# A change to a kernel

A Trainium2 kernel in raw Bass. Each change is traced through the code before it is run; then its result is given, and at the end why.

## The inputs

The reference program's inputs, by name, type and shape:

~~~text
L0_attn_x: float32 [2, 1024, 128]
L0_attn_Wq: float32 [128, 128]
L0_attn_Wk: float32 [128, 128]
L0_attn_Wv: float32 [128, 128]
L0_attn_Wbeta: float32 [128, 32]
L0_attn_bbeta: float32 [32]
L0_attn_Wo: float32 [128, 128]
L0_attn_bo: float32 [128]
L0_attn_ln_gamma: float32 [128]
L0_attn_ln_beta: float32 [128]
L0_ffn_router_w: float32 [8, 128]
L0_ffn_w1: float32 [8, 128, 512]
L0_ffn_w2: float32 [8, 512, 128]
L0_c: float32 [2, 128]
L0_wmod: float32 [128, 768]
~~~

## The kernel

This version passes the check below. Parts that the changes do not touch are left out, as marked.

~~~python
import numpy as np
import concourse.bass as bass
from concourse import mybir
from contextlib import ExitStack
F32 = mybir.dt.float32
BF16 = mybir.dt.bfloat16
U32 = mybir.dt.uint32
ALU = mybir.AluOpType
ACT = mybir.ActivationFunctionType
AX = mybir.AxisListType
P = 128
B, S, DM = 2, 1024, 128
H, DH, C = 16, 8, 2
HC = H * C
ROPE_HALF = DH // 2
NE, FF = 8, 512
TOPK = 2
NTOK = B * S
PAIRS = NTOK * TOPK
CAP = int(1.25 * PAIRS / NE) + 1
LN_EPS = 1e-5
DEN_EPS = 1e-6
TG = 4
GPB = S // (TG * P)
GROUPS = B * GPB
BLK = 32
BPT = P // BLK
SUB = 8
NSUB = BLK // SUB
HG = 4
NHG = H // HG
E1 = DH + 1
HALF = H // 2
SW = HALF * E1
HP = BLK // (C * DH)
PW = HP * E1
NB = TG * BPT
GT = TG * P
RW = DM + 2
CM = CAP - 1
CT = CM // P
ARENA = 24064
ROWS = 12 * 512
CH = (CT + 1) // 2 * P
NHALF = [(0, CH), (CH, CAP - CH)]
FT = FF // P
# ... lines 47 to 53 left out
NCONST = _at
WALL = 3 * DM + HC
ROWV = 3 * DM + HC
def constants():
# ... lines 58 to 82 left out
    tab = lambda f: np.tile(f(ang).astype(np.float32).reshape(S // P, P, ROPE_HALF).transpose(1, 0, 2).reshape(P, -1), (1, B))
# ... lines 84 to 90 left out
OUT_ORDER = list(range(GROUPS))
POOL_OUT = OUT_ORDER[1::4]
VECTOR_OUT = [g for g in OUT_ORDER if g not in POOL_OUT]
class Event:
    def __init__(self, sem, per, ahead):
        self.sem, self.per, self.ahead = sem, per, per if ahead else 0
    def now(self, step, k=None):
        return step * self.per + (self.ahead + (self.per if k is None else k))
    def before(self, step, k=None):
        assert self.ahead
        return step * self.per + (self.per if k is None else k)
class Part:
    def __init__(self, g, step, lo, hi, banks):
        self.g, self.step, self.lo, self.hi = g, step, lo, hi
        self.n = hi - lo
        self.tiles = range(lo, hi)
        self.T_y, self.T_o, self.T_n, self.T_l, self.T_h = banks
        self.stats = 2 * (2 * lo + 1) if lo else 0
def program(nc, x_d, wall_d, wo_d, rows_d, rwt_d, w1_d, w2_d, ct_d, wmod_d, const_d, bo_d, out_d):
    x_v = x_d.rearrange("b (g t p) c -> (b g) p t c", t=TG, p=P)
    out_v = out_d.rearrange("b (g t p) c -> (b g) p t c", t=TG, p=P)
    disp_d = nc.dram_tensor("dispatched", [ROWS, RW], F32, kind="Internal").ap()
    pair_d = nc.dram_tensor("pair_out", [PAIRS, DM], F32, kind="Internal").ap()
    pair_v = pair_d.rearrange("(g t p k) c -> g p t (k c)", t=TG, p=P, k=TOPK)
    def w1_v(e):
        return w1_d[bass.ds(e, 1), :, :].rearrange("e p f -> p (e f)")
    def w2_v(e):
        return w2_d[bass.ds(e, 1), :, :].rearrange("e (f p) h -> p (e f) h", p=P)
    ctx = ExitStack()
    with ctx:
        def sb(name, shape, dt=F32):
            return ctx.enter_context(nc.sbuf_tensor(name, shape, dt))
        def sem(name):
            return ctx.enter_context(nc.semaphore(name))
        ahead_of = {"dve": [], "act": [], "pe": [], "pool": [], "sp": []}
        def event(name, per, ahead=None):
            e = Event(sem(name), per, ahead)
            if ahead:
                ahead_of[ahead].append(e)
            return e
        const = sb("const", [P, NCONST])
        K = {n: const[:, s] for n, s in COL.items()}
# ... lines 133 to 156 left out
        def carver():
            at = [0]
            def carve(*shape):
                n = int(np.prod(shape))
                v = arena[:, at[0]:at[0] + n]
                at[0] += n
                assert at[0] <= ARENA
                names = "abcd"[:len(shape)]
                return v.rearrange(f"p ({' '.join(names)}) -> p {' '.join(names)}", **dict(zip(names, shape)))
            return carve
        carve = carver()
        X = sb("X", [P, GROUPS, TG * DM])
# ... lines 169 to 203 left out
        kT = sb("kT", [P, GT])
# ... lines 205 to 255 left out
        ps = ctx.enter_context(nc.psum_tensor("ps", [P, 8, 512], F32))
# ... lines 257 to 319 left out
        fqx_done = event("fqx_done", 1)
        kT_done = event("kT_done", 1)
        fkT_done = event("fkT_done", 1)
        qiT_done = event("qiT_done", 2)
        sd_group = event("sd_head_groups", NHG * TG, "pe")
# ... lines 325 to 381 left out
        def made(n, a):
            return 2 * (n - 1) + a + 1
        def whole(g):
            return Part(g, g, 0, TG, (T6, T7, T4, T4, T5))
        half_a = Part(GROUPS - 1, GROUPS - 1, 0, TG // 2, (T4, T5, T4, T4, T5))
        half_b = Part(GROUPS - 1, GROUPS, TG // 2, TG, (T6, T7, T6, T6, T7))
        def rope_table(name, g):
            v = K[name].rearrange("p (g t d) -> p g t d", g=GROUPS, t=TG)[:, bass.ds(g, 1), :, :]
            return v.rearrange("p g t d -> p (g t) d").unsqueeze(2).to_broadcast([P, TG, 2 * H, ROPE_HALF])
        def row_bank(u, a):
            return ps[:, 4 + (u * CT + a) % 4, :]
        def output_gate(g):
            return gate_b[:].rearrange("p b g c -> p (b g) c")[:, g:g + 1, :].to_broadcast([P, TG, DM])
        block = ctx.enter_context(nc.Block())
        def apart(eng):
            eng.sem_inc(s_apart, 1)
        def start_ahead(eng, who):
            for e in ahead_of[who]:
                eng.sem_inc(e.sem, e.ahead)
# ... lines 401 to 427 left out
            def slots(e):
                return disp_d[bass.ds(e * CAP, CM), :].rearrange("(p a) c -> p (a c)", a=CT)
# ... lines 430 to 432 left out
            def next_slots(u, i):
                sp.wait_ge(bT_ps[u].sem, bT_ps[u].now(i))
                sp.wait_ge(meta_done[u].sem, meta_done[u].now(i))
                sp.dma_start(xb[:, u, :, :].rearrange("p a c -> p (a c)"), slots(i * 2 + (u + 2))).then_inc(xb_in[u].sem, 16)
            def outs_gone(u, i):
                sp.wait_ge(osc[u].sem, osc[u].now(i))
                sp.sem_inc(outs_left[u].sem, 1)
# ... lines 440 to 467 left out
        def _(pool):
# ... lines 469 to 475 left out
            def inv_std(p, n):
                pool.wait_ge(stats_b.sem, stats_b.now(p.g, p.stats + (n + 1) * (2 * p.n + 1)))
                g_.tensor_tensor(rstd[:, 0, p.lo:p.hi], ve[:, 0, p.lo:p.hi], half_neg[:, 0, p.lo:p.hi], ALU.pow).then_inc(rstd_done.sem, 1)
            def gated_rows(p):
                pool.wait_ge(row_done.sem, row_done.now(p.step, 1))
                g_.tensor_tensor(gh[:, p.lo:p.hi], row[:, p.lo:p.hi, 0, 0:DM], group_table(gate_b, p.g, p.n), ALU.mult).then_inc(gh_done.sem, 1)
# ... lines 482 to 492 left out
            def group_table(v, g, tiles=TG):
                return v[:].rearrange("p b g c -> p (b g) c")[:, bass.ds(g, 1), :].to_broadcast([P, tiles, DM])
            def rows_of(v, g):
                return v[:, bass.ds(g, 1), :].rearrange("p g (t c) -> p (g t) c", c=DM)
            def rope_products(g):
                pool.wait_ge(raw_done.sem, raw_done.now(g))
                uv = raw[:, :, 0:2 * DM].rearrange("p t (h r d) -> p t h r d", r=2, d=ROPE_HALF)
                g_.tensor_tensor(m3[:], uv[:, :, :, 0, :], rope_table("sin", g), ALU.mult).then_inc(rope_b.sem, 1)
                g_.tensor_tensor(m4[:], uv[:, :, :, 1, :], rope_table("cos", g), ALU.mult).then_inc(rope_b.sem, 1)
            def residual_bias(g):
                pool.wait_ge(n1_done.sem, n1_done.now(g))
                pool.wait_ge(s_tables, 3)
                x_ = rows_of(X, g)
                g_.tensor_tensor(x_, x_, group_table(attn_b, g), ALU.add).then_inc(xb_done.sem, 1)
            def query_factors(g):
                pool.wait_ge(ex_done.sem, ex_done.now(g))
                g_.tensor_tensor(fq[:], ex[:, 0:TG * HC].unsqueeze(2).to_broadcast([P, TG * HC, NSUB]),
                                 K["qmask"].unsqueeze(1).to_broadcast([P, TG * HC, NSUB]), ALU.mult).then_inc(fq_done.sem, 1)
            def keys_decayed(g):
                pool.wait_ge(phi_done.sem, phi_done.now(g))
                for t in range(TG):
                    f = ex[:, (2 * TG + t) * HC:(2 * TG + t + 1) * HC].rearrange("p (h c) -> p h c", c=C)
                    g_.tensor_tensor(ks[:, t], phi[:, t, H:2 * H, :].unsqueeze(2).to_broadcast([P, H, C, DH]),
                                     f.unsqueeze(3).to_broadcast([P, H, C, DH]), ALU.mult).then_inc(ks_done.sem, 1)
            def mask_scores(g, t):
                pool.wait_ge(s_copied.sem, s_copied.now(g, t + 1))
                if t >= 2:
                    pool.wait_ge(w_done.sem, w_done.now(g, t - 1))
                else:
                    pool.wait_ge(w_done.sem, w_done.before(g, TG - 1 + t))
                g_.tensor_tensor(s_mk[:, t % 2], s_sb[:, t % 2].rearrange("p a (h t) -> p (a h) t", t=BLK),
                                 K["causal"].unsqueeze(1).to_broadcast([P, H, BLK]), ALU.mult).then_inc(s_masked.sem, 1)
            def mask_states(g, t):
                pool.wait_ge(st_done.sem, st_done.now(g, made(BPT * t + BPT - 1, 1)))
                if t >= 2:
                    pool.wait_ge(att_ps.sem, att_ps.now(g, t - 1))
                else:
                    pool.wait_ge(att_ps.sem, att_ps.before(g, TG - 1 + t))
                pairs = [P, BPT * 2, SW // PW, PW]
                g_.tensor_tensor(sbd[:, t % 2].rearrange("p j a (h w) -> p (j a) h w", w=PW),
                                 state[:, BPT * t:BPT * (t + 1)].rearrange("p j a w -> p (j a) w").unsqueeze(2).to_broadcast(pairs),
                                 K["smask"].rearrange("p (h w) -> p h w", w=PW).unsqueeze(1).to_broadcast(pairs), ALU.mult).then_inc(sbd_done.sem, 1)
            def pool_body(g, more):
                n = g + 1
                mask_scores(g, 2)
                mask_states(g, 2)
                if more:
                    rope_products(n)
                mask_scores(g, 3)
                mask_states(g, 3)
                if more:
                    query_factors(n)
                    residual_bias(n)
                    pool.wait_ge(u_ps.sem, u_ps.now(g))
                    keys_decayed(n)
                if more:
                    inv_std(whole(g), 0)
                    mask_scores(n, 0)
                    inv_std(whole(g), 1)
                    mask_states(n, 0)
                    mask_scores(n, 1)
                    gated_rows(whole(g))
                    mask_states(n, 1)
                    dispatch(whole(g))
                else:
                    inv_std(half_a, 0)
                    inv_std(half_a, 1)
                    inv_std(half_b, 0)
                    inv_std(half_b, 1)
                    dispatch(half_a)
                    dispatch(half_b)
                    gated_rows(half_a)
                    gated_rows(half_b)
            for n, at in enumerate((slice(1, 2), slice(2, GROUPS + 1))):
                pool.wait_ge(stats_a.sem, stats_a.now(0 if n == 0 else GROUPS - 1))
                g_.tensor_tensor(rstd[:, at], ve[:, at], half_neg[:, at], ALU.pow).then_inc(s_rstd, 1)
            pool.wait_ge(s_const, 16)
            rope_products(0)
            query_factors(0)
            keys_decayed(0)
            mask_scores(0, 0)
            mask_states(0, 0)
            mask_scores(0, 1)
            mask_states(0, 1)
            residual_bias(0)
            with pool.Fori(0, GROUPS - 1) as g:
                pool_body(g, True)
            pool_body(GROUPS - 1, False)
            with pool.Fori(0, NE // 2) as i:
                for u in range(2):
                    for a in range(CT):
                        pool.wait_ge(r_done[u].sem, r_done[u].now(i, a + 1))
                        apart(pool)
                        pool.indirect_dma_start(pair_d, bass.IndirectOffsetOnAxis(ap=meta[:, u, a, 0:1].bitcast(U32), axis=0),
                                                orow[:, u, a, :], None, bounds_check=PAIRS - 1, oob_is_err=False).then_inc(osc[u].sem, 16)
            pool.wait_ge(s_lastR, 2)
            pool.indirect_dma_start(pair_d, bass.IndirectOffsetOnAxis(ap=lastx[:, DM:DM + 1].bitcast(U32), axis=0),
                                    lastR[:], None, bounds_check=PAIRS - 1, oob_is_err=False).then_inc(s_lastS, 16)
            for n, g in enumerate(POOL_OUT):
                pool.wait_ge(s_yb[g], 16)
                g_.tensor_tensor(ys[:, g], yb[:, g, :, 0, :], yb[:, g, :, 1, :], ALU.add).then_inc(s_pys, 1)
                pool.wait_ge(s_pys, n + 1)
                g_.tensor_tensor(ys[:, g], ys[:, g], output_gate(g), ALU.mult).then_inc(s_pyg, 1)
                pool.wait_ge(s_pyg, n + 1)
                g_.tensor_tensor(yo[:, g].rearrange("p t c -> p (t c)"), ys[:, g].rearrange("p t c -> p (t c)"), X[:, g], ALU.add).then_inc(s_pyo, 1)
        @block.scalar
        def _(act):
            a_ = nc.scalar
            act.preload_act_table_set("natural_log_exp_and_others")
            start_ahead(act, "act")
            act.wait_ge(s_cs, 1)
            a_.activation(c_e[:], c_s[:], ACT.Exp, scale=-1.0).then_inc(s_ce, 1)
            def layer_input(g):
                act.wait_ge(n1T.sem, n1T.now(g))
                act.wait_ge(s_modc_sb, 3)
                a_.activation(hT[:], T4, ACT.Identity, bias=modc[:, 0, bass.ds(g, 1)], scale=modc[:, 1, bass.ds(g, 1)]).then_inc(hT_done.sem, 1)
            def projections(g):
                for t in range(TG):
                    act.wait_ge(proj.sem, proj.now(g, t + 1))
                    a_.copy(raw[:, t, :], ps[:, 5 - t % 2, 0:WALL]).then_inc(raw_done.sem, 1)
            def softplus(g):
                act.wait_ge(zclamp.sem, zclamp.now(g))
                a_.activation(ze[:], zl[:], ACT.Exp, scale=-1.0).then_inc(zexp.sem, 1)
                act.wait_ge(zexp.sem, zexp.now(g))
                a_.activation(zn[:], ze[:], ACT.Ln, bias=1.0).then_inc(zln.sem, 1)
            def factors(g):
                act.wait_ge(expo_ps.sem, expo_ps.now(g))
                for i in range(NSUB):
                    f = a_.activation(fk[:].rearrange("p t h i -> p (t h) i")[:, :, i], T5[:, i * TG * HC:(i + 1) * TG * HC],
                                      ACT.Exp, bias=K["kbias"][:, i:i + 1])
                f.then_inc(fk_done.sem, 1)
                a_.activation(ex[:], T4[:, 0:3 * TG * HC + TG * 2 * BPT], ACT.Exp, scale=-1.0).then_inc(ex_done.sem, 1)
            def feature_exp(g):
                act.wait_ge(rmin_done.sem, rmin_done.now(g))
                a_.activation(rexp[:], rmin[:], ACT.Exp).then_inc(rexp_done.sem, 1)
            def query_factors_T(g):
                act.wait_ge(tfq.sem, tfq.now(g))
                for j in range(HG):
                    f = a_.mul(fqx[:, :, :, j, :].rearrange("p t b s -> p (t b) s"),
                               T5.rearrange("p (n s) -> p n s", s=BLK), K["hmask"][:, j:j + 1])
                f.then_inc(fqx_done.sem, 1)
            def keys_T(g):
                act.wait_ge(tk.sem, tk.now(g))
                a_.copy(kT[:], T4).then_inc(kT_done.sem, 1)
            def values(g):
                act.wait_ge(s_dms, 1)
                act.wait_ge(raw_done.sem, raw_done.now(g))
                a_.copy(v1[:, :, :, 0:DH], raw[:, :, 2 * DM:3 * DM].rearrange("p t (h d) -> p t h d", d=DH)).then_inc(v1_done.sem, 1)
                act.wait_ge(v1_done.sem, v1_done.now(g))
                for j in range(BPT):
                    a_.mul(vx[:, :, j, :], v1[:].rearrange("p t h e -> p t (h e)"), K["blk"][:, j:j + 1]).then_inc(vx_done.sem, 1)
            def queries_T(g):
                for a, bank in enumerate((T4, T5)):
                    act.wait_ge(tqi.sem, tqi.now(g, a + 1))
                    a_.copy(qiT[:, a, :], bank).then_inc(qiT_done.sem, 1)
            def copy_scores(g, t):
                act.wait_ge(sd_group.sem, sd_group.now(g, NHG * (t + 1)))
                if t >= 2:
                    act.wait_ge(s_masked.sem, s_masked.now(g, t - 1))
                else:
                    act.wait_ge(s_masked.sem, s_masked.before(g, TG - 1 + t))
                a_.copy(s_sb[:, t % 2], S_ps).then_inc(s_copied.sem, 1)
            def output_T(p):
                act.wait_ge(yT_ps.sem, yT_ps.now(p.step))
                a_.copy(yT[:, p.lo * P:p.hi * P], p.T_y[:, p.lo * P:p.hi * P]).then_inc(yT_done.sem, 1)
            def second_input(p):
                act.wait_ge(n2T.sem, n2T.now(p.step))
                at = bass.ds(p.g, 1)
                a_.activation(h2T[:, p.lo * P:p.hi * P], p.T_n[:, p.lo * P:p.hi * P], ACT.Identity, bias=modc[:, 2, at], scale=modc[:, 3, at]).then_inc(h2T_done.sem, 1)
            def pair_rows(p):
                act.wait_ge(h2_ps.sem, h2_ps.now(p.step))
                act.wait_ge(rows_left.sem, rows_left.before(p.g))
                for k in range(TOPK):
                    a_.copy(row[:, p.lo:p.hi, k, 0:DM], p.T_h.rearrange("p (t c) -> p t c", c=DM)[:, p.lo:p.hi]).then_inc(row_done.sem, 1)
            def gap(p):
                act.wait_ge(dl_done.sem, dl_done.now(p.step))
                a_.activation(de[:, p.lo:p.hi], dl[:, p.lo:p.hi], ACT.Exp).then_inc(de_done.sem, 1)
            def act_body(g, more):
                n = g + 1
                act.wait_ge(o_ps.sem, o_ps.before(g))
                act.wait_ge(hT_done.sem, hT_done.now(g))
                a_.activation(h_keep[:], hT[:], ACT.Identity, bias=bo_col[:], scale=1.0).then_inc(keep_done.sem, 1)
                if more:
                    act.wait_ge(keep_done.sem, keep_done.now(g))
                    layer_input(n)
                copy_scores(g, 2)
                if more:
                    projections(n)
                    softplus(n)
                copy_scores(g, 3)
                if more:
                    factors(n)
                    feature_exp(n)
                    query_factors_T(n)
                    keys_T(n)
                    act.wait_ge(att_ps.sem, att_ps.now(g))
                    values(n)
                if more:
                    output_T(whole(g))
                    queries_T(n)
                    copy_scores(n, 0)
                    second_input(whole(g))
                    copy_scores(n, 1)
                    pair_rows(whole(g))
                    gap(whole(g))
                else:
                    output_T(half_a)
                    second_input(half_a)
                    output_T(half_b)
                    pair_rows(half_a)
                    gap(half_a)
                    second_input(half_b)
                    pair_rows(half_b)
                    gap(half_b)
            act.wait_ge(s_bo, 16)
            layer_input(0)
            projections(0)
            softplus(0)
            act.wait_ge(s_const, 16)
            factors(0)
            feature_exp(0)
            query_factors_T(0)
            keys_T(0)
            values(0)
            queries_T(0)
            copy_scores(0, 0)
            copy_scores(0, 1)
            with act.Fori(0, GROUPS - 1) as g:
                act_body(g, True)
            act_body(GROUPS - 1, False)
            act.preload_act_table(ACT.Silu)
            with act.Fori(0, NE // 2) as i:
                for u in range(2):
                    for f in range(FT):
                        for n, (c0, cn) in enumerate(NHALF):
                            k = 2 * f + n
                            act.wait_ge(up_ps[u].sem, up_ps[u].now(i, k + 1))
                            if k == 0:
                                act.wait_ge(r_ps[u].sem, r_ps[u].before(i))
                            a_.activation(hid[:, u, f, c0:c0 + cn], ps[:, k % 4, 0:cn], ACT.Silu).then_inc(hid_done[u].sem, 1)
        @block.vector
        def _(dve):
            v_ = nc.vector
            v_.memset(fill[:], 0.0).then_inc(s_fillms, 1)
            v_.memset(zero[:], 0.0).then_inc(s_fillms, 1)
            dve.wait_ge(s_fillms, 2)
            v_.memset(fill[:, :, DM:DM + 1], 1e9).then_inc(s_fillms, 1)
            v_.memset(v1[:, :, :, DH:E1], 1.0).then_inc(s_dms, 1)
            v_.memset(pre[:], 0.0).then_inc(s_dms, 1)
            start_ahead(dve, "dve")
            dve.wait_ge(s_dms, 2)
            v_.memset(state[:, 0], 0.0).then_inc(s_state0, 1)
            def layernorm(src, at, done, first, lo=0, hi=TG, ready=None):
                for t in range(lo, hi):
                    if ready:
                        dve.wait_ge(*ready(t))
                    v_.bn_stats(st6[:, at, t, :], src[:, t, :]).then_inc(done, 1)
                for t in range(lo, hi):
                    dve.wait_ge(done, first + (t - lo + 1))
                    apart(dve)
                    v_.bn_aggr(mv[:, at, t, :], st6[:, at, t, :]).then_inc(done, 1)
                dve.wait_ge(done, first + 2 * (hi - lo))
                v_.tensor_scalar(ve[:, at, lo:hi], mv[:, at, lo:hi, 1], LN_EPS, None, ALU.add).then_inc(done, 1)
            def rows_of(v, g):
                return v[:, bass.ds(g, 1), :].rearrange("p g (t c) -> p (g t) c", c=DM)
            def statistics(g):
                dve.wait_ge(s_x if g else s_x0, 16)
                layernorm(rows_of(X, g), g + 1, stats_a.sem, g * (2 * TG + 1))
            def normalised(g):
                dve.wait_ge(s_rstd, 1 if isinstance(g, int) else 2)
                at = bass.ds(g + 1, 1)
                for t in range(TG):
                    v_.tensor_scalar(n1[:, t, :], rows_of(X, g)[:, t, :], mv[:, at, t, 0:1].rearrange("p a o -> p (a o)"),
                                     rstd[:, at, t], ALU.subtract, ALU.mult).then_inc(n1_done.sem, 1)
            def decay_logits(g):
                dve.wait_ge(raw_done.sem, raw_done.now(g))
                v_.tensor_tensor(zn[:], raw[:, :, 3 * DM:WALL], vecs[:, 3 * DM:ROWV].unsqueeze(1).to_broadcast([P, TG, HC]), ALU.add).then_inc(zadd.sem, 1)
                dve.wait_ge(zadd.sem, zadd.now(g))
                v_.tensor_scalar(zl[:], zn[:], -30.0, None, ALU.max).then_inc(zclamp.sem, 1)
            def rope_products(g):
                uv = raw[:, :, 0:2 * DM].rearrange("p t (h r d) -> p t h r d", r=2, d=ROPE_HALF)
                v_.tensor_tensor(m1[:], uv[:, :, :, 0, :], rope_table("cos", g), ALU.mult).then_inc(rope_a.sem, 1)
                v_.tensor_tensor(m2[:], uv[:, :, :, 1, :], rope_table("sin", g), ALU.mult).then_inc(rope_a.sem, 1)
            def rates(g):
                dve.wait_ge(zln.sem, zln.now(g))
                v_.tensor_scalar(rate[:], zn[:], float(-np.log(0.999)), float(-np.log(0.001)), ALU.max, ALU.min).then_inc(rate_done.sem, 1)
                dve.wait_ge(rate_done.sem, rate_done.now(g))
            def block_rates(g):
                dve.wait_ge(sum_ps.sem, sum_ps.now(g))
                v_.tensor_tensor(sums[:], T4[:, 448:448 + BPT].unsqueeze(1).to_broadcast([P, TG * 2, BPT]),
                                 K["tile_half"].rearrange("p (a b) -> p a b", b=BPT), ALU.mult).then_inc(sums_done.sem, 1)
# ... lines 784 to 796 left out
                dve.wait_ge(ex_done.sem, ex_done.now(g))
                for t in range(TG):
                    f = ex[:, (TG + t) * HC:(TG + t + 1) * HC].rearrange("p (h c) -> p h c", c=C)
                    v_.tensor_tensor(qi[:, t], phi[:, t, 0:H, :].unsqueeze(2).to_broadcast([P, H, C, DH]),
                                     f.unsqueeze(3).to_broadcast([P, H, C, DH]), ALU.mult).then_inc(qi_done.sem, 1)
            def queries_T(g):
                dve.wait_ge(tq.sem, tq.now(g))
                for j in range(HG):
                    f = v_.tensor_scalar(qx[:, :, :, j, :].rearrange("p t b s -> p (t b) s"),
                                         T4.rearrange("p (n s) -> p n s", s=BLK), K["hmask"][:, j:j + 1], None, ALU.mult)
                f.then_inc(qx_done.sem, 1)
            def factors_T(g):
                dve.wait_ge(tfk.sem, tfk.now(g))
                v_.tensor_copy(fkT[:], T5).then_inc(fkT_done.sem, 1)
            def kept_decays(g):
                dve.wait_ge(ex_done.sem, ex_done.now(g))
                v_.tensor_copy(dec[:], ex[:, 3 * TG * HC:3 * TG * HC + TG * 2 * BPT]).then_inc(dec_done.sem, 1)
            def states(g, t, first=False):
                dve.wait_ge(u_ps.sem, u_ps.now(g, t + 1))
                for j in range(BPT):
                    n = BPT * t + j
                    for a in range(2):
                        if n:
                            dve.wait_ge(st_done.sem, st_done.now(g, made(n, a)))
                        elif first:
                            dve.wait_ge(s_state0, 1)
                            dve.wait_ge(dec_done.sem, dec_done.now(g))
                        else:
                            dve.wait_ge(carry_done.sem, carry_done.now(g - 1))
                            dve.wait_ge(dec_done.sem, dec_done.now(g))
                        if n == NB - 1 and a == 0:
                            dve.wait_ge(sbd_done.sem, sbd_done.now(g, 1))
                        at = (2 * t + a) * BPT + j
                        v_.scalar_tensor_tensor(state[:, (n + 1) % NB, a, :], state[:, n, a, :], dec[:, at:at + 1],
                                                U_ps[:, a, j, :], ALU.mult, ALU.add).then_inc(st_done.sem, 1)
            def gated(g, t):
                dve.wait_ge(sd_group.sem, sd_group.now(g, NHG * (t + 1)))
                dve.wait_ge(s_masked.sem, s_masked.now(g, t + 1))
                if t >= 2:
                    dve.wait_ge(att_ps.sem, att_ps.now(g, t - 1))
                else:
                    dve.wait_ge(att_ps.sem, att_ps.before(g, TG - 1 + t))
                v_.tensor_tensor(wts[:, t % 2].rearrange("p (a h) t -> p a (h t)", a=2), s_mk[:, t % 2].rearrange("p (a h) t -> p a (h t)", a=2),
                                 D_ps, ALU.mult).then_inc(w_done.sem, 1)
            def normed(g, t):
                dve.wait_ge(att_ps.sem, att_ps.now(g, t + 1))
                ov_ = O_ps.rearrange("p (h e) -> p h e", e=E1)
                v_.tensor_scalar(den[:, t, :], ov_[:, :, DH], DEN_EPS, None, ALU.add).then_inc(den_done.sem, 1)
                dve.wait_ge(den_done.sem, den_done.now(g, t + 1))
                v_.reciprocal(rden[:, t, :], den[:, t, :]).then_inc(rden_done.sem, 1)
                dve.wait_ge(rden_done.sem, rden_done.now(g, t + 1))
                v_.tensor_tensor(y[:, t], ov_[:, :, 0:DH], rden[:, t, :].unsqueeze(2).to_broadcast([P, H, DH]), ALU.mult).then_inc(y_done.sem, 1)
            def own_norm(p):
                dve.wait_ge(o_ps.sem, o_ps.now(p.step))
                layernorm(p.T_o.rearrange("p (t c) -> p t c", c=DM), 0, stats_b.sem, stats_b.now(p.g, p.stats), p.lo, p.hi)
                ag = attn_g[:].rearrange("p b g c -> p (b g) c")[:, bass.ds(p.g, 1), :].rearrange("p a c -> p (a c)")
                for t in p.tiles:
                    v_.scalar_tensor_tensor(z3[:, t, :], p.T_o[:, t * P:(t + 1) * P], mv[:, 0, t, 0:1], ag, ALU.subtract, ALU.mult).then_inc(z3_done.sem, 1)
                dve.wait_ge(rstd_done.sem, rstd_done.now(p.step, 1))
                dve.wait_ge(xb_done.sem, xb_done.now(p.g))
                for t in p.tiles:
                    dve.wait_ge(z3_done.sem, z3_done.now(p.g, t + 1))
                    v_.scalar_tensor_tensor(x2[:, t, :], z3[:, t, :], rstd[:, 0, t:t + 1], rows_of(X, p.g)[:, t, :], ALU.mult, ALU.add).then_inc(x2_done.sem, 1)
            def second_statistics(p):
                layernorm(x2, 0, stats_b.sem, stats_b.now(p.g, p.stats + 2 * p.n + 1), p.lo, p.hi,
                          ready=lambda t: (x2_done.sem, x2_done.now(p.g, t + 1)))
            def second_norm(p):
                dve.wait_ge(rstd_done.sem, rstd_done.now(p.step, 2))
                for t in p.tiles:
                    v_.tensor_scalar(n2[:, t, :], x2[:, t, :], mv[:, 0, t, 0:1], rstd[:, 0, t:t + 1], ALU.subtract, ALU.mult).then_inc(n2_done.sem, 1)
            def choice(p):
                at = slice(p.lo, p.hi)
                dve.wait_ge(lg_ps.sem, lg_ps.now(p.step))
                v_.tensor_copy(lg[:, at], p.T_l[:, 0:TG * NE].rearrange("p (t e) -> p t e", e=NE)[:, at]).then_inc(lg_done.sem, 1)
                dve.wait_ge(lg_done.sem, lg_done.now(p.step))
                apart(dve)
                for t in p.tiles:
                    v_.max(mx[:, t, :], lg[:, t, :]).then_inc(mx_done.sem, 1)
                for t in p.tiles:
                    dve.wait_ge(mx_done.sem, mx_done.now(p.g, t + 1))
                    apart(dve)
                    v_.max_index(ix[:, t, :], mx[:, t, :], lg[:, t, :]).then_inc(ix_done.sem, 1)
                v_.tensor_tensor(dl[:, at], mx[:, at, 1], mx[:, at, 0], ALU.subtract).then_inc(dl_done.sem, 1)
                dve.wait_ge(ix_done.sem, ix_done.now(p.g, p.hi))
                v_.tensor_copy(ef[:, at], ix[:, at, 0:TOPK]).then_inc(choice_steps.sem, 1)
                if p.lo == 0:
                    v_.tensor_copy(pre[:, 0, :], pre[:, TG, :]).then_inc(pre_done.sem, 1)
                dve.wait_ge(choice_steps.sem, choice_steps.now(p.step, 1))
                v_.tensor_tensor(oh[:, at], K["iota"].unsqueeze(1).unsqueeze(1).to_broadcast([P, p.n, TOPK, NE]),
                                 ef[:, at].unsqueeze(3).to_broadcast([P, p.n, TOPK, NE]), ALU.is_equal).then_inc(choice_steps.sem, 1)
                dve.wait_ge(choice_steps.sem, choice_steps.now(p.step, 2))
                v_.tensor_tensor(msk[:, at], oh[:, at, 0, :], oh[:, at, 1, :], ALU.add).then_inc(choice_steps.sem, 1)
                dve.wait_ge(choice_steps.sem, choice_steps.now(p.step, 3))
                for t in p.tiles:
                    dve.wait_ge(pre_done.sem, pre_done.now(p.g, t + 1))
                    v_.tensor_tensor(pre[:, t + 1, :], pre[:, t, :], msk[:, t, :], ALU.add).then_inc(pre_done.sem, 1)
            def slot(p):
                at = slice(p.lo, p.hi)
                dve.wait_ge(rk_ps.sem, rk_ps.now(p.step))
                rkv = p.T_l[:, 64:64 + TG * NE].rearrange("p (t e) -> p t e", e=NE)
                for k in range(TOPK):
                    f = v_.tensor_tensor(rm[:, at, k, :], oh[:, at, k, :], rkv[:, at], ALU.mult)
                f.then_inc(slot_steps.sem, 1)
                dve.wait_ge(slot_steps.sem, slot_steps.now(p.step, 1))
                v_.tensor_reduce(rk[:, at], rm[:, at], AX.X, ALU.add).then_inc(slot_steps.sem, 1)
                dve.wait_ge(slot_steps.sem, slot_steps.now(p.step, 2))
                v_.tensor_scalar(ov[:, at], rk[:, at], float(CAP), 1e6, ALU.is_ge, ALU.mult).then_inc(slot_steps.sem, 1)
                v_.scalar_tensor_tensor(sl[:, at], ef[:, at], float(CAP), rk[:, at], ALU.mult, ALU.add).then_inc(slot_steps.sem, 1)
                dve.wait_ge(slot_steps.sem, slot_steps.now(p.step, 4))
                dve.wait_ge(rows_left.sem, rows_left.before(p.g))
                v_.tensor_tensor(idx[:, at], sl[:, at], ov[:, at], ALU.add).then_inc(idx_done.sem, 1)
            def weights(p):
                at = slice(p.lo, p.hi)
                dve.wait_ge(de_done.sem, de_done.now(p.step))
                v_.tensor_scalar(dp[:, at], de[:, at], 1.0, None, ALU.add).then_inc(slot_steps.sem, 1)
                dve.wait_ge(slot_steps.sem, slot_steps.now(p.step, 5))
                v_.reciprocal(w0[:, at], dp[:, at]).then_inc(slot_steps.sem, 1)
                dve.wait_ge(slot_steps.sem, slot_steps.now(p.step, 6))
                v_.tensor_copy(row[:, at, 0, DM + 1], w0[:, at]).then_inc(wrow_done.sem, 1)
                v_.tensor_tensor(row[:, at, 1, DM + 1], w0[:, at], de[:, at], ALU.mult).then_inc(wrow_done.sem, 1)
                v_.tensor_copy(row[:, at, :, DM:DM + 1].bitcast(U32).rearrange("p t k o -> p t (k o)"), pid[:, at]).then_inc(prow_done.sem, 1)
            def residual(p):
                dve.wait_ge(gh_done.sem, gh_done.now(p.step))
                x_ = rows_of(X, p.g)[:, p.lo:p.hi, :]
                v_.tensor_tensor(x_, x2[:, p.lo:p.hi, :], gh[:, p.lo:p.hi, :], ALU.add).then_inc(base_done.sem, 1)
            def dve_body(g, more):
                n = g + 1
                if more:
                    normalised(n)
                normed(g, 0)
                states(g, 2)
                gated(g, 2)
                if more:
                    decay_logits(n)
                    rope_products(n)
                normed(g, 1)
                states(g, 3)
                if more:
                    rates(n)
                    block_rates(n)
                    rotated(n)
                gated(g, 3)
                if more:
                    dve.wait_ge(st_done.sem, st_done.now(g))
                    v_.tensor_scalar(state[:, 0], state[:, 0], K["keep"][:, bass.ds(n, 1)], None, ALU.mult).then_inc(carry_done.sem, 1)
                    features(n)
                    kept_decays(n)
                    normed(g, 2)
                    queries_T(n)
                    factors_T(n)
                    normed(g, 3)
                    own_norm(whole(g))
                    second_statistics(whole(g))
                    gated(n, 0)
                    second_norm(whole(g))
                    states(n, 0)
                    choice(whole(g))
                    states(n, 1)
                    gated(n, 1)
                    slot(whole(g))
                    weights(whole(g))
                    dve.wait_ge(prow_done.sem, prow_done.now(g))
                    v_.tensor_scalar(pid[:], pid[:], float(GT * TOPK), None, ALU.add).then_inc(pid_next.sem, 1)
                    dve.wait_ge(pid_next.sem, pid_next.now(g))
                    residual(whole(g))
                else:
                    own_norm(half_a)
                    normed(g, 2)
                    second_statistics(half_a)
                    second_norm(half_a)
                    normed(g, 3)
                    choice(half_a)
                    own_norm(half_b)
                    slot(half_a)
                    second_statistics(half_b)
                    second_norm(half_b)
                    weights(half_a)
                    choice(half_b)
                    slot(half_b)
                    weights(half_b)
                    residual(half_a)
                    residual(half_b)
            statistics(0)
            normalised(0)
            dve.wait_ge(s_c, 16)
            v_.tensor_scalar(c_s[:], cT[:], -80.0, None, ALU.max).then_inc(s_cs, 1)
            dve.wait_ge(s_ce, 1)
            v_.tensor_scalar(c_s[:], c_e[:], 1.0, None, ALU.add).then_inc(s_cs, 1)
            dve.wait_ge(s_cs, 2)
            v_.reciprocal(c_e[:], c_s[:]).then_inc(s_cs, 1)
            dve.wait_ge(s_cs, 3)
            v_.tensor_tensor(c_silu[:], cT[:], c_e[:], ALU.mult).then_inc(s_csilu, 1)
            dve.wait_ge(s_csilu, 1)
            v_.tensor_copy(c_rep[:], c_silu[:].unsqueeze(2).to_broadcast([P, B, P])).then_inc(s_crep, 1)
            dve.wait_ge(s_vecp, 1)
            v_.tensor_copy(vecs[:], ps[:, 1, 0:ROWV]).then_inc(s_vecs, 1)
            dve.wait_ge(s_modc, 1)
            mc = ps[:, 0, 0:4 * B].rearrange("p (j b) -> p j b", b=B)
            for b in range(B):
                v_.tensor_copy(modc[:, :, b * GPB:(b + 1) * GPB], mc[:, :, b:b + 1].to_broadcast([P, 4, GPB])).then_inc(s_modc_sb, 1)
            dve.wait_ge(s_modc_sb, 2)
            v_.tensor_scalar(modc[:, 1:4:2, :], modc[:, 1:4:2, :], 1.0, None, ALU.add).then_inc(s_modc_sb, 1)
            for g in range(1, GROUPS):
                statistics(g)
            decay_logits(0)
            dve.wait_ge(s_const, 16)
            v_.tensor_copy(tri_b[:], K["tri"]).then_inc(s_trib, 1)
            v_.tensor_copy(pid[:], K["pid"].rearrange("p (t k) -> p t k", k=TOPK)).then_inc(s_trib, 1)
            dve.wait_ge(s_trib, 2)
            rope_products(0)
            rates(0)
            block_rates(0)
            rotated(0)
            dve.wait_ge(s_modb, 1)
            for b in range(B):
                v_.tensor_copy(mod_b[:, b], ps[:, 2 + 4 * b:4 + 4 * b, :].rearrange("p w n -> p (w n)")[:, 0:6 * DM]).then_inc(s_gate, 1)
            features(0)
            kept_decays(0)
            queries_T(0)
            factors_T(0)
            states(0, 0, first=True)
            gated(0, 0)
            states(0, 1)
            gated(0, 1)
            dve.wait_ge(s_gate, 2)
            gv = mod_b[:].rearrange("p b (j c) -> p b j c", c=DM)[:, :, 2:6:3, :]
# ... lines 1023 to 1031 left out
            def per_group(v):
                return v.unsqueeze(2).to_broadcast([P, B, GPB, DM])
# ... lines 1034 to 1040 left out
            def last_slots():
                v_.memset(lastT[:, NE:NE + 1], 0.0).then_inc(s_lastT_sb, 1)
                dve.wait_ge(s_lastT, 1)
                v_.tensor_copy(lastT[:, 0:NE], T4[:, 0:NE]).then_inc(s_lastT_sb, 1)
                dve.wait_ge(s_lastT_sb, 2)
# ... lines 1046 to 1053 left out
            def slot_meta(u, i):
                dve.wait_ge(xb_in[u].sem, xb_in[u].now(i))
                dve.wait_ge(outs_left[u].sem, outs_left[u].before(i))
                v_.tensor_copy(meta[:, u], xb[:, u, :, DM:RW]).then_inc(meta_done[u].sem, 1)
            def rows(u, i, lo, hi):
                if lo == 0:
                    dve.wait_ge(meta_done[u].sem, meta_done[u].now(i))
                    dve.wait_ge(outs_left[u].sem, outs_left[u].before(i))
                for a in range(lo, hi):
                    dve.wait_ge(r_ps[u].sem, r_ps[u].now(i, a + 1))
                    v_.tensor_scalar(orow[:, u, a, :], row_bank(u, a)[:, 0:P], meta[:, u, a, 1:2], None, ALU.mult).then_inc(r_done[u].sem, 1)
# ... lines 1065 to 1071 left out
            def last_out(u, i):
                v_.tensor_copy(lastO[:, bass.ds(i * 2 + u, 1)], row_bank(u, CT - 1)[:, P:P + 1]).then_inc(r_done[u].sem, 1)
# ... lines 1074 to 1098 left out
        def _(pe):
# ... lines 1100 to 1111 left out
            def tr(out, in_, **kw):
                return nc.tensor.transpose(out, in_, ident[0:in_.shape[0], 0:in_.shape[0]])
            def norm_T(g):
                pe.wait_ge(n1_done.sem, n1_done.now(g))
                for t in range(TG):
                    f = tr(T4[:, t * P:(t + 1) * P], n1[:, t, :])
                f.then_inc(n1T.sem, 1)
            def project(g):
                pe.wait_ge(hT_done.sem, hT_done.now(g))
                for t in range(TG):
                    if t >= 2:
                        pe.wait_ge(raw_done.sem, raw_done.now(g, t - 1))
                    mm(ps[:, 5 - t % 2, 0:WALL], hT[:, t * P:(t + 1) * P], wall[:], start=True, stop=True).then_inc(proj.sem, 1)
# ... lines 1125 to 1146 left out
                    f = tr(T5[:, t * P:(t + 1) * P], fqv[:, t, :])
                f.then_inc(tfq.sem, 1)
            def key_T(g):
                pe.wait_ge(qx_done.sem, qx_done.now(g))
                for t in range(TG):
                    f = tr(T4[:, t * P:(t + 1) * P], phi[:, t, H:2 * H, :].rearrange("p h d -> p (h d)"))
                f.then_inc(tk.sem, 1)
                pe.wait_ge(fqx_done.sem, fqx_done.now(g))
                for t in range(TG):
                    f = tr(T5[:, t * P:(t + 1) * P], fk[:, t].rearrange("p h i -> p (h i)"))
                f.then_inc(tfk.sem, 1)
            def decayed_query_T(g):
                pe.wait_ge(qi_done.sem, qi_done.now(g))
                pe.wait_ge(kT_done.sem, kT_done.now(g))
                pe.wait_ge(fkT_done.sem, fkT_done.now(g))
                for a in range(2):
                    for t in range(TG):
                        f = tr(ps[:, 4 + a, t * P:(t + 1) * P], qi[:, t, a * HALF:(a + 1) * HALF].rearrange("p h c d -> p (h c d)"))
                    f.then_inc(tqi.sem, 1)
            def attention(g, t):
                if t == 0:
                    pe.wait_ge(qiT_done.sem, qiT_done.now(g))
                pe.wait_ge(sbd_done.sem, sbd_done.now(g, t + 1))
                pe.wait_ge(y_done.sem, y_done.now(g, t) if t else y_done.before(g))
                for j in range(BPT):
                    for a in range(2):
                        mm(O_ps[j * BLK:(j + 1) * BLK, a * SW:(a + 1) * SW], qiT[:, a, t * P + j * BLK:t * P + (j + 1) * BLK],
                           sbd[:, t % 2, j, a, :], start=(a == 0), stop=False, skip_group_check=True, tile_position=(0, j * BLK))
                pe.wait_ge(w_done.sem, w_done.now(g, t + 1))
                apart(pe)
                for n in range(H):
                    h = ((n % 8) // HG * 2 + n // 8) * HG + n % HG
                    for j in range(BPT):
                        r = slice(j * BLK, (j + 1) * BLK)
                        f = mm(O_ps[r, h * E1:(h + 1) * E1], wts[r, t % 2, n, :], v1[r, t, h, :], start=False, stop=True,
                               skip_group_check=True, tile_position=(j * BLK, j * BLK))
                f.then_inc(att_ps.sem, 1)
            def adds(g, t, first=False):
                if t:
                    pe.wait_ge(st_done.sem, st_done.now(g, 2 * t * BPT))
                else:
                    if not first:
                        pe.wait_ge(z3_done.sem, z3_done.now(g - 1))
                    pe.wait_ge(vx_done.sem, vx_done.now(g))
                    pe.wait_ge(ks_done.sem, ks_done.now(g))
                for a in range(2):
                    for c in range(HALF // HP):
                        h = a * HALF + c * HP
                        f = mm(U_ps[c * 32:(c + 1) * 32, a, :, :], ks[:, t, h:h + HP].rearrange("p h c d -> p (h c d)"),
                               vx[:, t, :, h * E1:h * E1 + PW], start=True, stop=True, tile_position=(0, c * 32))
                f.then_inc(u_ps.sem, 1)
            def scores(g, t):
                pe.wait_ge(s_copied.sem, s_copied.now(g, t) if t else s_copied.before(g))
                pe.wait_ge(w_done.sem, w_done.now(g, t) if t else w_done.before(g))
                apart(pe)
                for hg in range(NHG):
                    if hg >= 2:
                        pe.wait_ge(sd_group.sem, sd_group.now(g, NHG * t + hg - 1))
                        apart(pe)
                    r = slice(hg * 32, hg * 32 + 32)
                    for w, (st, mv_) in enumerate(((kT, qx), (fkT, fqx))):
                        for j in range(BPT):
                            f = mm(ps[j * BLK:(j + 1) * BLK, 2 * (hg % 2) + w, hg // 2 * P:(hg // 2 + 1) * P],
                                   st[r, t * P + j * BLK:t * P + (j + 1) * BLK], mv_[r, t, j].rearrange("p h s -> p (h s)"),
                                   start=True, stop=True, tile_position=(hg * 32, j * BLK))
                    f.then_inc(sd_group.sem, 1)
            def tile_ahead(g, t):
                adds(g, t)
                scores(g, t)
            def output_T(p):
                pe.wait_ge(y_done.sem, y_done.now(p.g, p.hi))
                for t in p.tiles:
                    f = tr(p.T_y[:, t * P:(t + 1) * P], y[:, t].rearrange("p h d -> p (h d)"))
                f.then_inc(yT_ps.sem, 1)
            def input_back(p):
                if p.T_o is T7:
                    pe.wait_ge(st_done.sem, st_done.now(p.g))
                pe.wait_ge(keep_done.sem, keep_done.now(p.g))
                for t in p.tiles:
                    mm(p.T_o[:, t * P:(t + 1) * P], h_keep[:, t * P:(t + 1) * P], ident, start=(t == p.lo), stop=False,
                       skip_group_check=True)
            def out_project(p):
                pe.wait_ge(yT_done.sem, yT_done.now(p.step))
                for t in p.tiles:
                    f = mm(p.T_o[:, t * P:(t + 1) * P], yT[:, t * P:(t + 1) * P], wo[:], start=False, stop=True,
                           skip_group_check=True)
                f.then_inc(o_ps.sem, 1)
            def second_T(p):
                pe.wait_ge(n2_done.sem, n2_done.now(p.g, p.hi))
                for t in p.tiles:
                    f = tr(p.T_n[:, t * P:(t + 1) * P], n2[:, t, :])
                f.then_inc(n2T.sem, 1)
            def route(p):
                pe.wait_ge(h2T_done.sem, h2T_done.now(p.step))
                for t in p.tiles:
                    f = mm(p.T_l[:, t * NE:(t + 1) * NE], h2T[:, t * P:(t + 1) * P], rwt[:], start=True, stop=True)
                f.then_inc(lg_ps.sem, 1)
                for t in p.tiles:
                    f = tr(p.T_h[:, t * P:(t + 1) * P], h2T[:, t * P:(t + 1) * P])
                f.then_inc(h2_ps.sem, 1)
            def ranks(p):
                pe.wait_ge(lg_done.sem, lg_done.now(p.step))
                pe.wait_ge(pre_done.sem, pre_done.now(p.g, p.hi + 1))
                rk_o = p.T_l[:, 64 + p.lo * NE:64 + p.hi * NE]
                mm(rk_o, tri_b[:], msk[:, p.lo:p.hi].rearrange("p t e -> p (t e)"), start=True, stop=False)
                mm(rk_o, ones_b[:], pre[:, p.lo:p.hi, :].rearrange("p t e -> p (t e)"), start=False, stop=True).then_inc(rk_ps.sem, 1)
            def pe_body(g, more):
                n = g + 1
                tile_ahead(g, 2)
                if more:
                    pe.wait_ge(slot_steps.sem, slot_steps.before(g))
                    pe.wait_ge(row_done.sem, row_done.before(g))
                    norm_T(n)
                    project(n)
                attention(g, 1)
                tile_ahead(g, 3)
                if more:
                    exponents(n)
                if more:
                    attention(g, 2)
                    query_T(n)
                    attention(g, 3)
                    key_T(n)
                    input_back(whole(g))
                    output_T(whole(g))
                    out_project(whole(g))
                    decayed_query_T(n)
                    scores(n, 0)
                    adds(n, 0)
                    pe.wait_ge(qiT_done.sem, qiT_done.now(n))
                    scores(n, 1)
                    second_T(whole(g))
                    adds(n, 1)
                    route(whole(g))
                    attention(n, 0)
                    ranks(whole(g))
                else:
                    pe.wait_ge(slot_steps.sem, slot_steps.before(g))
                    pe.wait_ge(row_done.sem, row_done.before(g))
                    input_back(half_a)
                    output_T(half_a)
                    out_project(half_a)
                    attention(g, 2)
                    attention(g, 3)
                    second_T(half_a)
                    input_back(half_b)
                    output_T(half_b)
                    route(half_a)
                    out_project(half_b)
                    ranks(half_a)
                    second_T(half_b)
                    route(half_b)
                    ranks(half_b)
            norm_T(0)
            project(0)
            pe.wait_ge(s_crep, 1)
            for b in range(B):
                mm(ps[:, 2 + 4 * b, :], c_rep[:, b, :], wmod[:, 0:512], start=True, stop=True)
                f = mm(ps[:, 3 + 4 * b, 0:256], c_rep[:, b, :], wmod[:, 512:768], start=True, stop=True)
            f.then_inc(s_modb, 1)
            pe.wait_ge(s_small, 32)
            pe.wait_ge(s_trib, 2)
            exponents(0)
            query_T(0)
            key_T(0)
            decayed_query_T(0)
            pe.wait_ge(s_gate, 2)
            adds(0, 0, first=True)
            scores(0, 0)
            tile_ahead(0, 1)
            attention(0, 0)
            with pe.Fori(0, GROUPS - 1) as g:
                pe_body(g, True)
            pe_body(GROUPS - 1, False)
            def slots_T(u, i):
                pe.wait_ge(xb_in[u].sem, xb_in[u].now(i))
                if u == 0:
                    pe.wait_ge(bT_done[1].sem, bT_done[1].before(i))
                    pe.wait_ge(hid_done[1].sem, hid_done[1].before(i, 2 * FT - 2))
                else:
                    pe.wait_ge(bT_done[0].sem, bT_done[0].now(i))
                    pe.wait_ge(hid_done[0].sem, hid_done[0].now(i, 2 * FT - 2))
                for a in range(CT):
# ... lines 1330 to 1373 left out
_OUT = ((B, S, DM), "float32")
def kernel(**inputs):
# ... lines 1376 to 1393 left out
    args = [nc.dram_tensor(n, v.shape, mybir.dt.from_np(v.dtype), kind="ExternalInput").ap() for n, v in arrays.items()]
    out = nc.dram_tensor("out", _OUT[0], F32, kind="ExternalOutput").ap()
# ... lines 1396 to 1399 left out
~~~

## The check

Each version is built for the chip and then run in the instruction-level simulator with its race detector on. The run must end, and the outputs must be finite and agree with the reference within bounds. A version can fail by a data race, a semaphore race, a deadlock, NaN or inf, wrong values, a read of memory that it has not written, or a refusal by the build. The simulator fills memory that was never written with NaN and refuses most reads of bytes that still belong to an earlier tile. The race detector takes semaphore waits and drains, with what follows from them, as order. Queue order serves between TensorE's matmuls and transposes, except in the row-tile case below; on another engine it does not order a compute instruction's write after an earlier compute instruction's read, whatever the distance. It also counts as data races, when nothing orders them, two engines on one PSUM bank and 32-partition quadrant, reads included; two matmuls from different row tiles of one tiling mode into one bank and quadrant; and two Pool instructions in which different Q7 cores both read or both write the same 16 partitions, the cores being counted from each operand's start partition. A wait on an engine's compute instruction covers its earlier compute instructions. Most reads of SBUF or PSUM bytes last written under another tensor's name are refused, padding included.

## Change 1, to the kernel above

~~~diff
--- before.py
+++ after.py
@@ -546,8 +546,8 @@
                     pool.wait_ge(u_ps.sem, u_ps.now(g))
                     keys_decayed(n)
                 if more:
+                    mask_scores(n, 0)
                     inv_std(whole(g), 0)
-                    mask_scores(n, 0)
                     inv_std(whole(g), 1)
                     mask_states(n, 0)
                     mask_scores(n, 1)
@@ -689,8 +689,8 @@
                     values(n)
                 if more:
                     output_T(whole(g))
+                    copy_scores(n, 0)
                     queries_T(n)
-                    copy_scores(n, 0)
                     second_input(whole(g))
                     copy_scores(n, 1)
                     pair_rows(whole(g))
@@ -846,9 +846,10 @@
                 v_.reciprocal(rden[:, t, :], den[:, t, :]).then_inc(rden_done.sem, 1)
                 dve.wait_ge(rden_done.sem, rden_done.now(g, t + 1))
                 v_.tensor_tensor(y[:, t], ov_[:, :, 0:DH], rden[:, t, :].unsqueeze(2).to_broadcast([P, H, DH]), ALU.mult).then_inc(y_done.sem, 1)
-            def own_norm(p):
+            def own_statistics(p):
                 dve.wait_ge(o_ps.sem, o_ps.now(p.step))
                 layernorm(p.T_o.rearrange("p (t c) -> p t c", c=DM), 0, stats_b.sem, stats_b.now(p.g, p.stats), p.lo, p.hi)
+            def own_norm(p):
                 ag = attn_g[:].rearrange("p b g c -> p (b g) c")[:, bass.ds(p.g, 1), :].rearrange("p a c -> p (a c)")
                 for t in p.tiles:
                     v_.scalar_tensor_tensor(z3[:, t, :], p.T_o[:, t * P:(t + 1) * P], mv[:, 0, t, 0:1], ag, ALU.subtract, ALU.mult).then_inc(z3_done.sem, 1)
@@ -945,9 +946,10 @@
                     queries_T(n)
                     factors_T(n)
                     normed(g, 3)
+                    own_statistics(whole(g))
+                    gated(n, 0)
                     own_norm(whole(g))
                     second_statistics(whole(g))
-                    gated(n, 0)
                     second_norm(whole(g))
                     states(n, 0)
                     choice(whole(g))
@@ -960,12 +962,14 @@
                     dve.wait_ge(pid_next.sem, pid_next.now(g))
                     residual(whole(g))
                 else:
+                    own_statistics(half_a)
                     own_norm(half_a)
                     normed(g, 2)
                     second_statistics(half_a)
                     second_norm(half_a)
                     normed(g, 3)
                     choice(half_a)
+                    own_statistics(half_b)
                     own_norm(half_b)
                     slot(half_a)
                     second_statistics(half_b)
@@ -1269,9 +1273,9 @@
                     key_T(n)
                     input_back(whole(g))
                     output_T(whole(g))
+                    scores(n, 0)
                     out_project(whole(g))
                     decayed_query_T(n)
-                    scores(n, 0)
                     adds(n, 0)
                     pe.wait_ge(qiT_done.sem, qiT_done.now(n))
                     scores(n, 1)
~~~

### Trace

1. The hunks, in order.
 - Pool `pool_body`: `mask_scores(n, 0)` moves ahead of `inv_std(whole(g), 0)`. It touches s_sb, s_mk, s_copied, w_done and s_masked.
 - ACT `act_body`: `copy_scores(n, 0)` moves ahead of `queries_T(n)`. It touches S_ps, s_sb, sd_group, s_copied and qiT.
 - DVE: `own_norm` is split into `own_statistics` (T_o, mv, stats_b) and the z3/x2 part. `gated(n, 0)` moves between them in the `more` branch; the tail calls both parts adjacently.
 - PE `pe_body`: `scores(n, 0)` moves ahead of `out_project(whole(g))` and `decayed_query_T(n)`. It touches kT, fkT, qx, fqx and ps banks 0-3.

2. Pool: can `mask_scores(n, 0)` before `inv_std` block a producer it needs? It waits `s_copied.now(n, 1)` and `w_done.before(n, TG - 1)`, the latter met by gated(g, 2). The copy comes from ACT, after `output_T(whole(g))`, whose yT_ps needs y_done from normed(g, 3). None of that needs rstd_done from inv_std, so no cycle arises.

3. ACT: `copy_scores(n, 0)` waits `sd_group.now(n, NHG)` and `s_masked.before(n, TG - 1)`. PE now issues scores(n, 0) before decayed_query_T(n), so ACT need not reach queries_T(n) first. queries_T(n) still waits tqi for each bank. In `scores`, `if hg >= 2` waits only on sd_group, PE's own count. No cycle here either.

4. DVE: `own_statistics(whole(g))` waits o_ps, which out_project gives after yT_done; ACT's output_T precedes copy_scores(n, 0). Then gated(n, 0) waits s_masked from step 2. Pool reaches inv_std(…, 0) afterwards with stats_b already incremented by own_statistics. own_norm's wait `rstd_done.now(p.step, 1)` follows. Does z3 lose a wait? Its T_o and mv reads follow the o_ps wait and layernorm's final count wait `first + 2 * (hi - lo)`, still earlier on DVE. For half_a and half_b the two calls are adjacent, as in the old body. This hunk closes.

5. PE: which waits cover the operands of scores(n, 0) now? With g = 0, n = 1, it reads `((kT, qx), (fkT, fqx))`. Its own waits are `s_copied.before(1)` (copy_scores(0, 3)) and `w_done.before(1)` (gated(0, 3)). key_T(1) has already waited qx_done and fqx_done, so qx and fqx are ordered.

6. The waits for kT and fkT sit only in `decayed_query_T`: `pe.wait_ge(kT_done.sem, kT_done.now(g))` and `pe.wait_ge(fkT_done.sem, fkT_done.now(g))`. That call now comes after scores(1, 0). Does something else cover fkT? PE's output_T(whole(0)) waits `y_done.now(0, 4)`, given by DVE's normed(0, 3). DVE order is queries_T(1), factors_T(1), normed(0, 3), and a wait covers the engine's earlier instructions. So fkT's write is ordered.

7. Does something else cover kT? The writer is ACT: `act.wait_ge(tk.sem, tk.now(g))`, then `a_.copy(kT[:], T4)`. tk is raised midway in PE's key_T(1). After that PE meets:
 - fqx_done, from query_factors_T(1), which ACT issues before keys_T(1);
 - st_done in input_back, DVE's states(0, 3), earlier still;
 - keep_done.now(0), from the start of act_body(0);
 - y_done.now(0, 4), step 6;
 - s_copied and w_done, step 5.

8. Could y_done carry kT transitively? After tk, DVE's progress depends on `tfk` and `att_ps.now(0, 4)`, PE signals that need no kT. The left-out `features` cannot supply the order: it precedes normed(0, 2), whose y_done attention(0, 3) waits for, and tk comes only after attention(0, 3). The yT_done wait in out_project would have covered ACT's keys_T, since ACT's output_T follows keys_T, but it too now comes after scores(1, 0).

9. Middle and last loop trips (g = 3, or GROUPS - 2) have the same list: kT_done is never passed before the read. The prologue keeps decayed_query_T(0) before scores(0, 0), and scores(n, 1) follows decayed_query_T(n), so only scores(n, 0) is exposed. The Trainium skill states that engines run in parallel and synchronise only through semaphores, so ACT's SBUF write and PE's stationary read have no order. Stale keys of group 0 could also be used, giving wrong values.

10. PSUM: scores(n, 0) writes banks 0-3 while ACT copies T4 or T6; the printed waits on s_copied and w_done free banks 0-3, as they did at the old place.

11. Weighing: the missing order on kT exists on every schedule from the first loop trip. The stale values are a consequence of the same fault, and no hang was found. The expected result is a data race between ACT's copy into kT and the score matmuls that read it.

Verdict before the run: it fails with a data race (chance of passing: 4 in 100).

### Result

The version failed with a data race.

~~~text
RaceCondition: Single-core race (core 0)
READ(kT) without proper synchronization with prior op WRITE(kT) which is Activation instruction #49, but this READ is only synchronized with Activation instructions through #48.
Prior Instruction I-675 : ACT TensorCopy wait:S[k_T_ps]>=R[Activation_tmp_604] out=[dt.float32@kT_set:[[512, 128], [1, 512]]] in=[dt.float32@ps_set+2048:[[4096, 128], [1, 512]]]  update:S[kT_done]++1
Current Instruction I-2705 :  PE Matmult out=[dt.float32@ps_set:[[4096, 32], [1, 128]]] in=[dt.float32@arena_set+15232:[[24064, 32], [1, 128]], dt.float32@kT_set:[[512, 32], [1, 32]]] start_tensor_calc=True stop_tensor_calc=True tile_size=(32, 32) tile_position=(0, 0) 
~~~

## Trying a fix

Step 7 found it: I-675 is the `keys_T` copy into `kT`, Activation #49; I-2705, the first `scores(n, 0)` matmul at tile_position (0, 0), is ordered only through #48. That call needs `kT_done.now(n)` in front; `fkT` has step 6's order.

~~~diff
--- before.py
+++ after.py
@@ -1274,4 +1274,5 @@
                     input_back(whole(g))
                     output_T(whole(g))
+                    pe.wait_ge(kT_done.sem, kT_done.now(n))
                     scores(n, 0)
                     out_project(whole(g))
~~~

The wait orders ACT's copy into `kT` before every moved score matmul. It should not deadlock: `keys_T(n)` needs `tk`, which PE raises earlier in `key_T(n)`, and ACT reaches it without any result of `scores(n, 0)`. The count is the one `decayed_query_T(n)` already uses. The remaining risk is a second fault from the other moves; their printed waits still cover `s_sb`, `s_mk`, `wts` and banks 0 to 3, so a pass is likely. Chance of passing: 91 in 100.

The patched version passed the check.

The run confirms that the added `kT_done` wait closes the race; the patched version was not run on a chip. It cures the fault and keeps every move. It holds back nothing that could safely start earlier in that order: the first matmul of `scores(n, 0)` reads `kT`, and `out_project` already waits for `yT_done`, whose copy follows `keys_T(n)` on ACT. The wait could also stand in `scores` for `t == 0`. The forecast's cover for banks 0 to 3 rests partly on left-out bank definitions.

## Why change 1 failed

The deciding rule, that engines are ordered only through semaphores, comes from the Trainium skill's architecture page. Before the change two waits that cover the copy into `kT` stood ahead of `scores(n, 0)`: `kT_done` in `decayed_query_T`, and `yT_done` in `out_project`, whose ACT copy follows `keys_T`. The move put both behind the read. A chip is exposed too: the matmul could read the previous group's keys or a mixture. This was not run on a chip.

The trace in hindsight. The verdict was right, and by the right cause. Steps 6 to 8 decided it: they separate `fkT`, which keeps an order, from `kT`, which loses both of its covers. The patched version bears this out, since a wait on `kT_done` alone was enough.

Step 4 is false in "with stats_b already incremented by own_statistics". `mask_scores(n, 0)` waits for nothing in `own_statistics`, so Pool may reach `inv_std` first; its own wait on `stats_b` supplies the order.

Step 9 is false in "Middle and last loop trips (g = 3, or GROUPS - 2)". `GROUPS` is 2 · 2 = 4, so `Fori(0, GROUPS - 1)` runs g = 0, 1, 2; the middle trip is 1, the last 2, and g = 3 is the tail, which has no `scores(n, 0)`.

Step 10 rests partly on left-out bank definitions; the message's offset 2048 = 4 · 512 does place the `T4` copy in bank 4.

To carry over. When a consumer is moved earlier on one engine's queue, list every wait it moves past and check, for each operand, whether a remaining wait reaches that operand's writer, directly or through what follows from it, rather than only earlier instructions.
